# A change to a kernel

A Trainium2 kernel in raw Bass. Each change is traced through the code before it is run; then its result is given, and at the end why.

## The inputs

From the reference program:

~~~python
kernel_name = 'mk_prb_d1_jaxref_r4_e641d0'
_drawn_inputs = setup_inputs
def setup_inputs(seed: int=0):
    np.random.seed(seed)
    _w = jnp.asarray
    def _L0_attn_setup():
        import jax, jax.numpy as jnp
        import numpy as np
        B, S, H, NH = (1, 1024, 256, 16)
        DH = H // NH
        def _split_heads(x):
            b, s, h = x.shape
            return jnp.transpose(x.reshape(b, s, NH, DH), (0, 2, 1, 3))
        key = jax.random.key(seed)
        ks = jax.random.split(key, 9)
        sc = 0.02
        return {'queries': jax.random.normal(ks[0], (B, S, H), jnp.float32), 'keys': jax.random.normal(ks[1], (B, S, H), jnp.float32), 'values': jax.random.normal(ks[2], (B, S, H), jnp.float32), 'Wq_w': jax.random.normal(ks[3], (H, H), jnp.float32) * sc, 'Wq_b': jax.random.normal(ks[4], (H,), jnp.float32) * sc, 'Wk_w': jax.random.normal(ks[5], (H, H), jnp.float32) * sc, 'Wk_b': jax.random.normal(ks[6], (H,), jnp.float32) * sc, 'Wv_w': jax.random.normal(ks[7], (H, H), jnp.float32) * sc, 'Wv_b': jax.random.normal(ks[8], (H,), jnp.float32) * sc}
    _L0_attn_in = _L0_attn_setup()
    def _L0_ffn_setup():
        import jax, jax.numpy as jnp
        import numpy as np
        MAX_VAL = 100.0
        key = jax.random.key(seed)
        k1, k2, k3 = jax.random.split(key, 3)
        B, S, D_IN, D_OUT = (4, 2048, 256, 256)
        x = jax.random.normal(k1, (B, S, D_IN), dtype=jnp.float32)
        weights = jax.random.normal(k2, (D_OUT, D_IN), dtype=jnp.float32)
        scale = jnp.ones((D_OUT,), dtype=jnp.float32)
        bias = jax.random.normal(k3, (D_OUT,), dtype=jnp.float32)
        return {'x': x, 'weights': weights, 'scale': scale, 'bias': bias}
    _L0_ffn_in = _L0_ffn_setup()
    _d = {'L0_attn_queries': _L0_attn_in['queries'], 'L0_attn_keys': _L0_attn_in['keys'], 'L0_attn_values': _L0_attn_in['values'], 'L0_attn_Wq_w': _L0_attn_in['Wq_w'], 'L0_attn_Wq_b': _L0_attn_in['Wq_b'], 'L0_attn_Wk_w': _L0_attn_in['Wk_w'], 'L0_attn_Wk_b': _L0_attn_in['Wk_b'], 'L0_attn_Wv_w': _L0_attn_in['Wv_w'], 'L0_attn_Wv_b': _L0_attn_in['Wv_b'], 'L0_ffn_weights': _L0_ffn_in['weights'], 'L0_ffn_scale': _L0_ffn_in['scale'], 'L0_ffn_bias': _L0_ffn_in['bias']}
    _x0 = _d['L0_attn_queries']
    _d['L0_attn_queries'] = jax.random.normal(jax.random.fold_in(jax.random.key(seed), 1), (16, 1024, 256), dtype=_x0.dtype)
    del _x0
    return _d
def setup_inputs(seed=0):
    import zlib
    import numpy as np
    out = dict(_drawn_inputs(seed))
    spreads = {'L0_ffn_scale': (1.0, 0.2)}
    factors = {'L0_attn_keys': 8.0,
     'L0_attn_values': 8.0,
     'L0_attn_Wq_w': 8.0,
     'L0_attn_Wq_b': 8.0,
     'L0_attn_Wk_w': 8.0,
     'L0_attn_Wk_b': 55.889,
     'L0_attn_Wv_w': 8.0,
     'L0_attn_Wv_b': 64.0}
    for name, (base, spread) in spreads.items():
        noise = np.random.default_rng([zlib.crc32(name.encode()), seed]).standard_normal(out[name].shape)
        drawn = base * np.exp(spread * noise) if base else spread * noise
        out[name] = jnp.asarray(drawn.astype(out[name].dtype))
    for name, factor in factors.items():
        out[name] = (out[name] * factor).astype(out[name].dtype)
    return out
~~~

## The kernel

This version passes the check below. Parts that the changes do not touch are left out, as marked.

~~~python
from contextlib import ExitStack
import concourse.bass as bass
from concourse import mybir
FP32 = mybir.dt.float32
BF16 = mybir.dt.bfloat16
FP32R = mybir.dt.float32r
ALU = mybir.AluOpType
ACT = mybir.ActivationFunctionType
AX = mybir.AxisListType
def attention_block(nc: bass.Bass, x, keys_t, values_t, wq_t, bq, wk_t, bk, wv_t, bv, wf_t, scale, bias, out):
    P = 128
    NB, S, H = x.shape
    T = keys_t.shape[1]
    NH = 16
    DH = H // NH
    EPS = 1e-5
    LIMIT = 100.0
    BANK = 512
    IC = H // P
    HALF = NH // 2
    GROUP = 4
    J = H * 4 // S * 4
    NST = S // P
    NTH = T // BANK
    NTC = T // P
    NA = S // BANK
    TERMS = (0, 0, 1)
    KTERMS = (0, 1, 0)
    KS = len(TERMS) * DH
    MROWS = 3
    KM = KS + MROWS
    SIDES = 2
    SIDE = P // SIDES
    PAIRS = HALF // SIDES
    LOADS = SIDES * 2 * len(TERMS) * 16
    QUADS = HALF // GROUP * NA * (NTC // 2)
    UNITS = QUADS * GROUP
    DUOS = UNITS // 2
    TILES = HALF * NST * NTH
    EXP_SCALE = float(DH) ** -0.5
    ctx = ExitStack()
    with ctx:
        def sb(name, shape, dt):
            return ctx.enter_context(nc.sbuf_tensor(name, shape, dt))
        def sem(name):
            return ctx.enter_context(nc.semaphore(name))
        recip_dram = nc.dram_tensor("recip", (HALF, S), FP32, kind="Internal").ap()
# ... lines 48 to 52 left out
        probs = sb("probs", [P, 2 * GROUP, 2 * BANK], FP32)
        parts = sb("parts", [P, 2, 2, S], FP32)
        parts_r = parts[:, :, :, :].bitcast(FP32R)
        proj = sb("proj", [P, 2, BANK], FP32)
        mrows = sb("mrows", [MROWS * HALF, S], FP32)
        xin = sb("xin", [P, NA, J, H], FP32)
        xn = sb("xn", [P, NA, J, H], FP32)
        xnT = sb("xnT", [P, NA, IC, BANK], FP32)
        dense = sb("dense", [P, NA, 2, BANK], FP32)
        base_new = sb("base_new", [P, NA, J * H], FP32)
        base_cur = sb("base_cur", [P, NA, J * H], FP32)
        taken = sb("taken", [P, 2, BANK], FP32)
        fin = sb("fin", [P, 2, S], FP32)
        wq_sb = sb("wq_sb", [P, IC, H], FP32)
        wf_sb = sb("wf_sb", [P, IC, H], FP32)
        bias_parts = sb("bias_parts", [3, H], BF16)
        bias_ones = sb("bias_ones", [3, P], BF16)
        sums = sb("sums", [HALF * S // P, P], FP32)
        ident = sb("ident", [P, P], FP32)
        identb = sb("identb", [P, P], BF16)
# ... lines 73 to 86 left out
        ones_row = vones[0:1, 0, 0:HALF, :, 1]
# ... lines 88 to 90 left out
        wv_sb = probs[:, 4, BANK:2 * BANK].rearrange("p (c o) -> p c o", c=IC)
        wft_sb = probs[:, 5, 0:BANK].rearrange("p (c o) -> p c o", c=IC)
        sign_sb = probs[:, 5, BANK:2 * BANK].rearrange("p (c o) -> p c o", c=IC)
        key_proj = [dense[:, a, :, :] for a in range(NTH)]
        key_parts = [base_cur[:, :, :], fin[:, :, :]]
        key_parts_r = [part.bitcast(FP32R) for part in key_parts]
        scale_row = probs[0:1, 6, 0:H]
        bv_row = probs[0:1, 6, H:2 * H]
        bias_row = probs[0:1, 6, 2 * H:3 * H]
        bias_hml = probs[0:1, 7, 0:2 * H].bitcast(BF16).rearrange("o (k c) -> o k c", c=H)
        score_ps = [ctx.enter_context(nc.psum_tensor(f"score_ps{i}", [P, 2 * BANK], FP32)) for i in range(2)]
        value_ps = ctx.enter_context(nc.psum_tensor("value_ps", [P, BANK], FP32))
        RING = 3
        ring = [ctx.enter_context(nc.psum_tensor(f"ring{i}", [P, BANK], FP32)) for i in range(RING)]
        s_id = sem("s_id")
        s_ones = sem("s_ones")
# ... lines 107 to 109 left out
        s_wq = sem("s_wq")
# ... lines 111 to 113 left out
        s_ks = sem("s_ks")
        s_kd = sem("s_kd")
        s_vp = sem("s_vp")
        s_vr = sem("s_vr")
        s_sc = sem("s_sc")
        s_bs = sem("s_bs")
        s_bd = sem("s_bd")
        s_sg = sem("s_sg")
        s_ws = sem("s_ws")
        s_xin = sem("s_xin")
# ... lines 124 to 127 left out
        s_xn = sem("s_xn")
        s_xT = sem("s_xT")
        s_xTc = sem("s_xTc")
# ... lines 131 to 133 left out
        s_split = sem("s_split")
        s_load = [[sem(f"s_load{i}{g}") for g in range(2)] for i in range(2)]
        s_f = sem("s_f")
        s_dense = sem("s_dense")
        s_clip = sem("s_clip")
        s_nrm = sem("s_nrm")
        s_base = sem("s_base")
        s_badd = sem("s_badd")
# ... lines 142 to 148 left out
        s_rows = [sem(f"s_rows{i}") for i in range(2)]
# ... lines 150 to 161 left out
        def wait(eng, s, value):
            if not (isinstance(value, int) and value <= 0):
                eng.wait_ge(s, value)
        def quad_of(q):
            return q // (NA * NTC // 2), q // (NTC // 2) % NA, q % (NTC // 2)
        def unit_of(u):
            g, a, tp = quad_of(u // GROUP)
            return 2 * g + u % 2, a, 2 * tp + u % GROUP // 2
        def ring_order(jobs, first):
            return [(*job, (first + n) % RING) for n, job in enumerate(jobs)]
        AHEAD = ([("turn", a, 0) for a in range(NA)] + [("project", a, i) for a in range(NA) for i in range(2)]
                 + [("dense", a, i) for a in range(NA) for i in range(2)])
        AHEAD_DUOS = [1, 3, 5, 7, 10, 12, 15, 18, 21, 24]
        LEAD = 48
        ROWS_DUO = 22
        RECIP_UNIT = 14
        KEY_JOBS = ring_order([(n // 2, n % 2) for n in range(2 * NTH)], 0)
        SCALE_BANK = len(KEY_JOBS) % RING
        VALUE_JOBS = ring_order([(n,) for n in range(NTC // 2)], len(KEY_JOBS) + 1)
# ... lines 181 to 183 left out
        def duo_maxima(d):
            return [(LEAD + 4 * d + k, (4 * d + k + (d > ROWS_DUO)) % RING) for k in range(4)]
        ROWS_BANK = 4 * (ROWS_DUO + 1) % RING
        def duo_job(d):
            return (AHEAD[AHEAD_DUOS.index(d)], AHEAD_DUOS.index(d)) if d in AHEAD_DUOS else (None, None)
        def score_tile(u, ahead):
            return (u + (sum(2 * d + 1 <= u for d in AHEAD_DUOS) if ahead else 0)) % 2
        def place(b, hh, n):
            if n >= TILES:
                if hh == 1 and isinstance(b, int) and b == NB - 1:
                    return None
                b, hh, n = (b, 1, n - TILES) if hh == 0 else (b + 1, 0, n - TILES)
            pair, st, th, side = n // (SIDES * NST * NTH), n // (SIDES * NTH) % NST, n // SIDES % NTH, n % SIDES
            return b, hh, side, pair, st, th
        def run(eng, half_step):
            half_step(0, 0, True, None, None, True, False)
            half_step(0, 1, True, (0, 0), None, False, True)
            with eng.Fori(1, NB - 1) as b:
                half_step(b, 0, True, (b - 1, 1), (b - 1, 0), True, False)
                half_step(b, 1, True, (b, 0), (b - 1, 1), False, True)
            half_step(NB - 1, 0, True, (NB - 2, 1), (NB - 2, 0), False, False)
            half_step(NB - 1, 1, True, (NB - 1, 0), (NB - 2, 1), False, False)
            half_step(NB, 0, False, (NB - 1, 1), (NB - 1, 0), False, False)
            half_step(NB, 1, False, None, (NB - 1, 1), False, False)
        block = ctx.enter_context(nc.Block())
        @block.sync
        def _(sp):
            def load_x(b):
                sp.dma_start(xin[:, :, :, :], x[b].rearrange("(a p j) c -> p a j c", p=P, j=J)).then_inc(s_xin, 16)
            def stack_keys(oc):
                for side in range(SIDES):
                    for r, term in enumerate(KTERMS):
                        row = side * SIDE + r * DH
                        sp.dma_start(kstack_f[row:row + DH, oc * PAIRS:(oc + 1) * PAIRS, :],
                                     key_parts[term][side * SIDE:(side + 1) * SIDE, oc, :]).then_inc(s_kd, 16)
            def fixed(value):
                return value if isinstance(value, int) else sp.to_reg(value)
            def pack_sums(b, hh):
                first, second = fixed((b * 4 + hh * 2 + 2) * 32), fixed((b * 4 + hh * 2 + 2) * 32)
                sp.wait_ge(s_gather[0], first)
                sp.wait_ge(s_gather[1], second)
                sp.dma_start(sums[:, :], fin[0:P:DH, 1, :]).then_inc(s_pack, 16)
            def spread_reciprocals(b, hh):
                sp.wait_ge(s_rec, b * 2 + hh + 1)
                sp.dma_start(recip_dram.rearrange("h (c s) -> (h c) s", s=P), sums[:, :]).then_inc(s_keep, 16)
                sp.wait_ge(s_keep, (b * 2 + hh + 1) * 16)
                sp.dma_start(fin[:, 1, :], recip_dram.unsqueeze(1).broadcast_to([HALF, DH, S])).then_inc(s_spread, 16)
            def load_queries(b, hh, g):
                for side in range(SIDES):
                    for pair in (2 * g, 2 * g + 1):
                        for r, term in enumerate(TERMS):
                            row = side * SIDE + r * DH
                            sp.dma_start(qstack_f[hh][row:row + DH, pair, :],
                                         parts[side * SIDE + pair:(side + 1) * SIDE:PAIRS, term, hh, :]
                                         ).then_inc(s_load[hh][g], 16)
            def gather(b, hh, a):
                before, now = fixed((b * 2 + hh) * 16), fixed(b * 8 + hh * 4 + a + 1)
                if a == 0:
                    wait(sp, s_out, before)
                sp.wait_ge(s_taken, now)
                g = a // NA
                for side in range(SIDES):
                    row = side * SIDE + g * 2 * DH
                    sp.dma_start(fin[row:row + 2 * DH, :, (a % NA) * BANK:(a % NA + 1) * BANK],
                                 taken[side * SIDE:(side + 1) * SIDE, a % 2, :]).then_inc(s_gather[a % 2], 16)
# ... lines 249 to 252 left out
            sp.dma_start(wft_sb, wf_t.rearrange("(c p) o -> p c o", p=P)).then_inc(s_wf, 16)
            sp.dma_start(scale_row, scale).then_inc(s_wf, 16)
            sp.dma_start(bias_row, bias).then_inc(s_wf, 16)
            sp.dma_start(wq_sb[:, :, :], wq_t.rearrange("(c p) o -> p c o", p=P)).then_inc(s_wq, 16)
            sp.dma_start(bq_sb[:, :], bq).then_inc(s_wq, 16)
            sp.dma_start(vals_sb, values_t.rearrange("(c p) t -> p c t", p=P)).then_inc(s_wv, 16)
            sp.dma_start(wv_sb, wv_t.rearrange("(c p) o -> p c o", p=P)).then_inc(s_wv, 16)
            sp.dma_start(bv_row, bv).then_inc(s_wv, 16)
            sp.wait_ge(s_bs, 4)
            sp.dma_start(bias_parts[:, :], bias_hml[:, 0:3, :]).then_inc(s_bd, 16)
            sp.wait_ge(s_ks, NA)
            sp.wait_ge(s_ones, 3)
            for oc in range(2):
                stack_keys(oc)
            sp.wait_ge(s_split, NA)
            load_queries(0, 0, 0)
            sp.wait_ge(s_kd, 2 * SIDES * len(KTERMS) * 16)
            def scored(b, hh, units):
                now = fixed((b * 2 + hh) * UNITS + units)
                sp.wait_ge(s_scores, now)
            def half_step(b, hh, now, att, last, prep, ahead):
                if now:
                    if last:
                        scored(*last, UNITS)
                    load_queries(b, hh, 1)
                if last:
                    gather(*last, 3)
                    pack_sums(*last)
                if prep:
                    sp.wait_ge(s_badd, b * 4 + 4)
                    load_x(b + 1)
                if last:
                    spread_reciprocals(*last)
                    fb, fh = last
                    result = out[fb].rearrange("(f p j) c -> f p (j c)", f=2, p=P)[fh]
                    sp.wait_ge(s_res, fb * 2 + fh + 1)
                    sp.dma_start(result, fin[:, 1, :]).then_inc(s_out, 16)
                if now and hh == 1:
                    sp.wait_ge(s_badd, b * 4 + 4)
                    sp.dma_start(base_cur[:, :, :], base_new[:, :, :]).then_inc(s_bcopy, 16)
                if att:
                    gather(*att, 0)
                if now and hh == 0:
                    if att:
                        scored(*att, UNITS // 2)
                    load_queries(b, 1, 0)
                if ahead:
                    sp.wait_ge(s_split, b * NA + 2 * NA)
                    scored(*att, UNITS // 2)
                    load_queries(b + 1, 0, 0)
                if att:
                    gather(*att, 1)
                if now:
                    sp.wait_ge(s_mrow, b * 2 + hh + 1)
                    for side in range(SIDES):
                        sp.dma_start(qstack_f[hh][side * SIDE + KS:side * SIDE + KM, :, :],
                                     mrows[side * MROWS * PAIRS:(side + 1) * MROWS * PAIRS, :]
                                     ).then_inc(s_rows[hh], 16)
                if att:
                    gather(*att, 2)
# ... lines 313 to 315 left out
        def _(pe):
            users, tile_users = [], []
            def bank(b, n, s, per, k, shift=0):
                if len(users) >= RING:
                    s0, per0, k0, shift0 = users[-RING]
                    wait(pe, s0, (b + shift0) * per0 + k0)
                assert n == len(users) % RING
                users.append((s, per, k, shift))
                return ring[n]
            def tile(b, n, s, per, k, shift=0):
                if len(tile_users) >= 2:
                    s0, per0, k0, shift0 = tile_users[-2]
                    wait(pe, s0, (b + shift0) * per0 + k0)
                assert n == len(tile_users) % 2
                tile_users.append((s, per, k, shift))
                return score_ps[n]
# ... lines 332 to 371 left out
            def turn_maxima(b, hh, to):
                ps = bank(b, to, s_mrow, 2, hh + 1)
                pe.wait_ge(s_ms, b * 2 + hh + 1)
                rows = ps[0:MROWS * HALF, :].bitcast(BF16)
                for st in range(NST):
                    mm = pe.transpose(rows[:, st * P:(st + 1) * P], mparts[:, st, :, :, :], identb[:, :])
                mm.then_inc(s_mT, 1)
            def next_batch(b, kind, a, i, to):
                if kind == "turn":
                    ps = tile(b, to, s_xTc, 2, a + 1, 1)
                    pe.wait_ge(s_xn, (b + 1) * NA + a + 1)
                    for ic in range(IC):
                        for j in range(J):
                            mm = pe.transpose(ps[:, ic * BANK + j * P:ic * BANK + (j + 1) * P],
                                              xn[:, a, j, ic * P:(ic + 1) * P], ident[:, :])
                    mm.then_inc(s_xT, 1)
                elif kind == "project":
                    ps = tile(b, to, s_qr, 4, a * 2 + i + 1, 1)
                    pe.wait_ge(s_xTc, (b + 1) * NA + a + 1)
                    for ic in range(IC):
                        mm = pe.matmul(ps[:, 0:BANK], wq_sb[:, ic, i * P:(i + 1) * P], xnT[:, a, ic, :],
                                       start=(ic == 0), stop=(ic == IC - 1))
                    mm.then_inc(s_q, 1)
                else:
                    ps = tile(b, to, s_dense, 4, a * 2 + i + 1, 1)
                    for j in range(2):
                        dst = ps[:, j * H:(j + 1) * H]
                        pe.matmul(dst, bias_ones[:, :], bias_parts[:, :], start=True, stop=False)
                        for ic in range(IC):
                            col = (i * 2 + j) * P
                            mm = pe.matmul(dst, xnT[:, a, ic, col:col + P], wf_sb[:, ic, :],
                                           start=False, stop=(ic == IC - 1))
                    mm.then_inc(s_f, 1)
            pe.wait_ge(s_wk, 48)
            for n, (a, oc, to) in enumerate(KEY_JOBS):
                ps = bank(-1, to, s_kr, 0, n + 1)
                for ic in range(IC):
                    mm = pe.matmul(ps[:, :], wk_sb[:, ic, oc * P:(oc + 1) * P],
                                   keys_sb[:, ic, a * BANK:(a + 1) * BANK],
                                   start=(ic == 0), stop=(ic == IC - 1))
                mm.then_inc(s_kp, 1)
            pe.wait_ge(s_id, 6)
            pe.wait_ge(s_wf, 48)
            ps = bank(-1, SCALE_BANK, s_ws, 0, 1)
            pe.matmul(ps[:, 0:H], ones_row, scale_row, start=True, stop=True).then_inc(s_sc, 1)
            pe.wait_ge(s_wq, 32)
            for n, job in enumerate(AHEAD):
                if job == ("dense", 0, 0):
                    pe.wait_ge(s_bd, 16)
                    pe.wait_ge(s_ones, 3)
                    pe.wait_ge(s_ws, 1)
                next_batch(-1, *job, n % 2)
            pe.wait_ge(s_wv, 48)
            for n, to in VALUE_JOBS:
# ... lines 426 to 437 left out
            def half_step(b, hh, now, att, last, prep, ahead):
                if hh == 0:
                    users[-RING:] = [(s, per, k, shift - 1) for s, per, k, shift in users[-RING:]]
                    tile_users[-2:] = [(s, per, k, shift - 1) for s, per, k, shift in tile_users[-2:]]
                for d in range(DUOS):
                    most = duo_maxima(d)
                    job, n = duo_job(d)
                    if att:
                        scores(b, hh, att, 2 * d, score_tile(2 * d, ahead))
                    if ahead and job:
                        next_batch(b, *job, (2 * d + 1 + n) % 2)
                    if att:
                        scores(b, hh, att, 2 * d + 1, score_tile(2 * d + 1, ahead))
                    if now:
                        for n, to in most[:2]:
                            maxima(b, hh, n, to)
                    if last if d < 2 else att:
                        weigh(*(last if d < 2 else att), (d // 2 - 1) % QUADS, d % 2)
                    if now:
                        for n, to in most[2:]:
                            maxima(b, hh, n, to)
                        if d == ROWS_DUO:
                            turn_maxima(b, hh, ROWS_BANK)
            run(pe, half_step)
        @block.scalar
        def _(act):
            def exponentials(b, hh, u, src):
                q = u // GROUP
                if u % GROUP == 0:
                    wait(act, s_pv, b * 2 * QUADS + hh * QUADS + q - 1)
                act.wait_ge(s_scores, b * 2 * UNITS + hh * UNITS + u + 1)
                nc.scalar.activation(probs[:, q % 2 * GROUP + u % GROUP, :], score_ps[src][:, :],
                                     ACT.Exp, scale=EXP_SCALE).then_inc(s_probs, 1)
            def take(b, hh, a):
                wait(act, s_gather[a % 2], (b * 4 + hh * 2 + a // 2) * 32)
                act.wait_ge(s_pv, b * 2 * QUADS + hh * QUADS + 4 * a + 4)
                nc.scalar.activation(taken[:, a % 2, :], value_ps[:, :], ACT.Copy).then_inc(s_taken, 1)
            def take_rows(b, hh):
                act.wait_ge(s_mT, b * 2 + hh + 1)
                wait(act, s_rows[1 - hh], (b + hh) * 32)
                nc.scalar.activation(mrows[:, :], ring[ROWS_BANK][0:MROWS * HALF, :].bitcast(BF16),
                                     ACT.Copy).then_inc(s_mrow, 1)
            def take_job(b, kind, a, i, src):
                if kind == "turn":
                    wait(act, s_f, (b + 1) * 4)
                    act.wait_ge(s_xT, (b + 1) * NA + a + 1)
                    nc.scalar.activation(xnT[:, a, :, :], score_ps[src][:, :].rearrange("p (c s) -> p c s", c=IC),
                                         ACT.Copy).then_inc(s_xTc, 1)
                elif kind == "project":
                    if i == 0:
                        wait(act, s_split, (b + 1) * NA + a)
                    act.wait_ge(s_q, (b + 1) * 4 + a * 2 + i + 1)
                    nc.scalar.activation(proj[:, i, :], score_ps[src][:, 0:BANK], ACT.Relu,
                                         bias=bq_sb[:, i:i + 1]).then_inc(s_qr, 1)
                else:
                    if a == 0 and i == 0:
                        wait(act, s_badd, (b + 1) * 4)
                    act.wait_ge(s_f, (b + 1) * 4 + a * 2 + i + 1)
                    nc.scalar.activation(dense[:, a, i, :], score_ps[src][:, 0:BANK], ACT.Copy).then_inc(s_dense, 1)
            act.wait_ge(s_wk, 48)
            for n, (a, oc, src) in enumerate(KEY_JOBS):
                act.wait_ge(s_kp, n + 1)
                nc.scalar.activation(key_proj[a][:, oc, :], ring[src][:, :], ACT.Relu,
                                     bias=bk_sb[:, oc:oc + 1]).then_inc(s_kr, 1)
            act.wait_ge(s_wq, 32)
            for n, job in enumerate(AHEAD):
                if job == ("dense", 0, 0):
                    act.wait_ge(s_ks, NTH)
                take_job(-1, *job, n % 2)
            act.wait_ge(s_id, 6)
            for n, src in VALUE_JOBS:
                act.wait_ge(s_vp, n + 1)
                nc.scalar.activation(vones[:, 2 * n:2 * n + 2, :, :, 0],
                                     ring[src][:, :].rearrange("p (i h d) -> p i h d", i=2, d=DH),
                                     ACT.Relu).then_inc(s_vr, 1)
            def half_step(b, hh, now, att, last, prep, ahead):
                for d in range(DUOS):
                    job, n = duo_job(d)
                    if att:
                        exponentials(*att, 2 * d, score_tile(2 * d, ahead))
                    if ahead and job:
                        take_job(b, *job, (2 * d + 1 + n) % 2)
                    if att:
                        exponentials(*att, 2 * d + 1, score_tile(2 * d + 1, ahead))
                    if last and d == 1:
                        take(*last, 3)
                    if att and d % 8 == 1 and d > 1:
                        take(*att, d // 8 - 1)
                    if now and d == ROWS_DUO:
                        take_rows(b, hh)
            run(act, half_step)
        @block.vector
        def _(dve):
            def reduce_bank(b, hh, n, src):
                where = place(b, hh, n)
                if where is None:
                    return
                side, pair, st, th = where[2:]
                h = side * PAIRS + pair
                dve.wait_ge(s_mm, b * 2 * TILES + hh * TILES + n + 1)
                nc.vector.tensor_reduce(mx[:, st, h, th:th + 1], ring[src][:, :], AX.X, ALU.max).then_inc(s_mx, 1)
# ... lines 539 to 553 left out
            def statistics(b, a, j):
                if (a, j) == (0, 0):
                    dve.wait_ge(s_xin, (b + 1) * 16 + 16)
                nc.vector.bn_stats(stats[:, a, j, :], xin[:, a, j, :]).then_inc(s_stats, 1)
            def aggregate(a, j):
                nc.vector.bn_aggr(meanvar[:, a, j, :], stats[:, a, j, :]).then_inc(s_mv, 1)
            def reciprocals(b, hh):
                dve.wait_ge(s_pack, (b * 2 + hh + 1) * 16)
                nc.vector.reciprocal(sums[:, :], sums[:, :]).then_inc(s_rec, 1)
            def split_keys(a):
                high, low = (part[:, :, a * BANK:(a + 1) * BANK] for part in key_parts_r)
                dve.wait_ge(s_kr, 2 * a + 2)
                nc.vector.tensor_copy(high, key_proj[a]).then_inc(s_kc, 1)
                dve.wait_ge(s_kc, a + 1)
                nc.vector.tensor_tensor(low, key_proj[a], key_parts[0][:, :, a * BANK:(a + 1) * BANK],
                                        ALU.subtract).then_inc(s_ks, 1)
            nc.vector.memset(bias_ones[:, :], 1.0).then_inc(s_ones, 1)
            nc.vector.memset(kstack_f[:, 0:PAIRS, :], 1.0).then_inc(s_ones, 1)
            ROW_TILES = [(a, j) for a in range(NA) for j in range(J)]
            for a, j in ROW_TILES:
                statistics(-1, a, j)
            dve.wait_ge(s_stats, len(ROW_TILES))
            for a, j in ROW_TILES:
                aggregate(a, j)
            dve.wait_ge(s_wf, 48)
            nc.vector.tensor_scalar(sign_sb, wft_sb, 0.0, 2.0, ALU.is_ge, ALU.mult).then_inc(s_sg, 1)
            parts_bf = [bias_hml[:, k, :] for k in range(3)]
            nc.vector.tensor_copy(parts_bf[0], bias_row).then_inc(s_bs, 1)
            dve.wait_ge(s_bs, 1)
            nc.vector.tensor_tensor(bias_row, bias_row, parts_bf[0], ALU.subtract).then_inc(s_bs, 1)
            dve.wait_ge(s_bs, 2)
            nc.vector.tensor_copy(parts_bf[1], bias_row).then_inc(s_bs, 1)
            dve.wait_ge(s_bs, 3)
            nc.vector.tensor_tensor(parts_bf[2], bias_row, parts_bf[1], ALU.subtract).then_inc(s_bs, 1)
            dve.wait_ge(s_sg, 1)
            nc.vector.tensor_scalar(sign_sb, sign_sb, 1.0, None, ALU.subtract).then_inc(s_sg, 1)
            dve.wait_ge(s_sg, 2)
            dve.wait_ge(s_sc, 1)
            scale_ps = ring[SCALE_BANK][:, 0:H]
            for ic in range(IC):
                ins = nc.vector.tensor_tensor(wf_sb[:, ic, :], scale_ps, sign_sb[:, ic, :], ALU.mult)
            ins.then_inc(s_ws, 1)
            for a in range(NTH):
                split_keys(a)
            dve.wait_ge(s_ks, NTH)
            for n in range(LEAD):
                reduce_bank(-1, 1, TILES + n, n % RING)
            def half_step(b, hh, now, att, last, prep, ahead):
                for d in range(DUOS):
                    if prep and d == 17:
                        dve.wait_ge(s_stats, (b + 2) * 8)
                    if now:
                        for n, src in duo_maxima(d):
                            reduce_bank(b, hh, n, src)
                            if n == TILES - 1:
                                split_maxima(b, hh)
                    if last and d == RECIP_UNIT // 2:
                        reciprocals(*last)
                    if prep and 9 <= d < 17:
                        statistics(b, *ROW_TILES[d - 9])
                    if prep and 17 <= d < 21:
                        for a, j in ROW_TILES[2 * (d - 17):2 * (d - 17) + 2]:
                            aggregate(a, j)
            run(dve, half_step)
        @block.gpsimd
        def _(pool):
            def tt(dst, in0, in1, op):
                return nc.gpsimd.tensor_tensor(dst, in0, in1, op)
            ones_block = C_ONE.broadcast_to([P, 2 * BANK]).rearrange("p (o s) -> p o s", o=2)
            def root(b, a):
# ... lines 624 to 640 left out
                tt(r, r, newton[:, :], ALU.mult).then_inc(s_rc, 1)
                pool.wait_ge(s_rc, step + 7)
                tt(m, meanvar[:, a, :, 0], mone, ALU.mult).then_inc(s_rc, 1)
                pool.wait_ge(s_rc, step + 8)
                tt(m, m, r, ALU.mult).then_inc(s_rstd, 1)
            def normalise(b, a):
                if a == 0:
                    wait(pool, s_base, (b + 1) * NA)
                    wait(pool, s_xT, (b + 1) * NA)
                pool.wait_ge(s_rstd, (b + 1) * NA + a + 1)
                tt(xn[:, a, 0, :], xin[:, a, 0, :], rstd[:, a, 0:1].broadcast_to([P, H]), ALU.mult).then_inc(s_nrm, 1)
                pool.wait_ge(s_nrm, (b + 1) * NA + a + 1)
                tt(xn[:, a, 0, :], xn[:, a, 0, :], shift[:, a, 0:1].broadcast_to([P, H]), ALU.add)
                for j in range(1, J):
                    ins = nc.gpsimd.tensor_scalar(xn[:, a, j, :], xin[:, a, j, :], rstd[:, a, j:j + 1],
                                                  shift[:, a, j:j + 1], ALU.mult, ALU.add)
                ins.then_inc(s_xn, 1)
            def split_queries(b, a):
                if a == 0:
                    for hh in range(2):
                        for g in range(2):
                            wait(pool, s_load[hh][g], (b + 1) * LOADS)
                cols = slice(a * BANK, (a + 1) * BANK)
                pool.wait_ge(s_qr, (b + 1) * 4 + a * 2 + 2)
                tt(parts_r[:, 0, :, cols], proj[:, :, :], ones_block, ALU.mult).then_inc(s_qc, 1)
                pool.wait_ge(s_qc, (b + 1) * 2 + a + 1)
                tt(parts_r[:, 1, :, cols], proj[:, :, :], parts[:, 0, :, cols], ALU.subtract).then_inc(s_split, 1)
            def base(b):
                wait(pool, s_bcopy, (b + 1) * 16)
                for a in range(NA):
                    pool.wait_ge(s_xn, (b + 1) * NA + a + 1)
                    pool.wait_ge(s_dense, (b + 1) * 4 + 2 * a + 1)
                    tt(base_new[:, a, :], xin[:, a, :, :].rearrange("p j c -> p (j c)"),
                       xn[:, a, :, :].rearrange("p j c -> p (j c)"), ALU.add).then_inc(s_base, 1)
                    for i in range(2):
                        k = (b + 1) * 4 + a * 2 + i + 1
                        nc.gpsimd.tensor_scalar(dense[:, a, i, :], dense[:, a, i, :], LIMIT, -LIMIT,
                                                ALU.min, ALU.max).then_inc(s_clip, 1)
                        if i == 0:
                            pool.wait_ge(s_base, (b + 1) * NA + a + 1)
                            pool.wait_ge(s_dense, k + 1)
                        pool.wait_ge(s_clip, k)
                        part = base_new[:, a, i * BANK:(i + 1) * BANK]
                        tt(part, part, dense[:, a, i, :], ALU.add).then_inc(s_badd, 1)
            def finish(b, hh):
                pool.wait_ge(s_spread, (b * 2 + hh + 1) * 16)
                tt(fin[:, 0, :], fin[:, 0, :], fin[:, 1, :], ALU.mult).then_inc(s_norm, 1)
                pool.wait_ge(s_norm, b * 2 + hh + 1)
                pool.wait_ge(s_bcopy, b * 16 + 16)
                tt(fin[:, 1, :].rearrange("p (a q j) -> p a q j", a=NA, j=J),
                   base_cur[:, hh, :].rearrange("p (a q j) -> p a q j", a=NA, j=J),
                   fin[:, 0, :].rearrange("p (a j q) -> p a q j", a=NA, j=J), ALU.add).then_inc(s_res, 1)
# ... lines 693 to 705 left out
            for a in range(NA):
                normalise(-1, a)
            for a in range(NA):
                split_queries(-1, a)
            base(-1)
            def half_step(b, hh, now, att, last, prep, ahead):
                if ahead:
                    split_queries(b, 0)
                if last:
                    finish(*last)
                if prep:
                    for a in range(NA):
                        root(b, a)
                    for a in range(NA):
                        normalise(b, a)
                if ahead:
                    split_queries(b, 1)
                    base(b)
            run(pool, half_step)
def kernel(**inputs):
# ... lines 726 to 728 left out
    def head_order(a):
        return a.reshape(4, 4, 16, *a.shape[1:]).swapaxes(1, 2).reshape(a.shape)
# ... lines 731 to 747 left out
    args = [nc.dram_tensor(k, v.shape, mybir.dt.from_np(v.dtype), kind="ExternalInput").ap() for k, v in arrays.items()]
    out = nc.dram_tensor("out", g["attn_queries"].shape, FP32, kind="ExternalOutput").ap()
# ... lines 750 to 752 left out
~~~

## The check

Each version is built for the chip and then run in the instruction-level simulator with its race detector on. The run must end, and the outputs must be finite and agree with the reference within bounds. A version can fail by a data race, a semaphore race, a deadlock, NaN or inf, wrong values, a read of memory that it has not written, or a refusal by the build. The simulator fills memory that was never written with NaN and refuses most reads of bytes that still belong to an earlier tile.

## Change 1, to the kernel above

~~~diff
--- before.py
+++ after.py
@@ -54,19 +54,22 @@
         parts = sb("parts", [P, 2, 2, S], FP32)
         parts_r = parts[:, :, :, :].bitcast(FP32R)
         proj = sb("proj", [P, 2, BANK], FP32)
-        mrows = sb("mrows", [MROWS * HALF, S], FP32)
+        mrows = proj[0:MROWS * HALF, :, :].rearrange("p o s -> p (o s)")
         xin = sb("xin", [P, NA, J, H], FP32)
         xn = sb("xn", [P, NA, J, H], FP32)
-        xnT = sb("xnT", [P, NA, IC, BANK], FP32)
-        dense = sb("dense", [P, NA, 2, BANK], FP32)
+        turned = proj
+        xnT_high = sb("xnT_high", [P, NA, IC, BANK], FP32R)
+        xnT_low = sb("xnT_low", [P, NA, IC, BANK], FP32R)
+        xnT_high_f = xnT_high[:, :, :, :].bitcast(FP32)
+        dense = sb("dense", [P, 2, BANK], FP32)
         base_new = sb("base_new", [P, NA, J * H], FP32)
         base_cur = sb("base_cur", [P, NA, J * H], FP32)
         taken = sb("taken", [P, 2, BANK], FP32)
         fin = sb("fin", [P, 2, S], FP32)
-        wq_sb = sb("wq_sb", [P, IC, H], FP32)
-        wf_sb = sb("wf_sb", [P, IC, H], FP32)
-        bias_parts = sb("bias_parts", [3, H], BF16)
-        bias_ones = sb("bias_ones", [3, P], BF16)
+        wq_high = sb("wq_high", [P, IC, H], FP32R)
+        wq_low = sb("wq_low", [P, IC, H], FP32R)
+        wf_sb = sb("wf_sb", [P, IC, H], FP32R)
+        affine = sb("affine", [P, 2, H], FP32)
         sums = sb("sums", [HALF * S // P, P], FP32)
         ident = sb("ident", [P, P], FP32)
         identb = sb("identb", [P, P], BF16)
@@ -91,13 +94,13 @@
         wv_sb = probs[:, 4, BANK:2 * BANK].rearrange("p (c o) -> p c o", c=IC)
         wft_sb = probs[:, 5, 0:BANK].rearrange("p (c o) -> p c o", c=IC)
         sign_sb = probs[:, 5, BANK:2 * BANK].rearrange("p (c o) -> p c o", c=IC)
-        key_proj = [dense[:, a, :, :] for a in range(NTH)]
+        wq_sb = probs[:, 6, BANK:2 * BANK].rearrange("p (c o) -> p c o", c=IC)
+        key_proj = [base_new[:, a, :].rearrange("p (o t) -> p o t", o=2) for a in range(NTH)]
         key_parts = [base_cur[:, :, :], fin[:, :, :]]
         key_parts_r = [part.bitcast(FP32R) for part in key_parts]
-        scale_row = probs[0:1, 6, 0:H]
-        bv_row = probs[0:1, 6, H:2 * H]
-        bias_row = probs[0:1, 6, 2 * H:3 * H]
-        bias_hml = probs[0:1, 7, 0:2 * H].bitcast(BF16).rearrange("o (k c) -> o k c", c=H)
+        scale_row = probs[0:1, 7, 0:H]
+        bv_row = probs[0:1, 7, H:2 * H]
+        bias_row = probs[0:1, 7, 2 * H:3 * H]
         score_ps = [ctx.enter_context(nc.psum_tensor(f"score_ps{i}", [P, 2 * BANK], FP32)) for i in range(2)]
         value_ps = ctx.enter_context(nc.psum_tensor("value_ps", [P, BANK], FP32))
         RING = 3
@@ -116,8 +119,10 @@
         s_vp = sem("s_vp")
         s_vr = sem("s_vr")
         s_sc = sem("s_sc")
-        s_bs = sem("s_bs")
-        s_bd = sem("s_bd")
+        s_wh = sem("s_wh")
+        s_xs = sem("s_xs")
+        s_xh = sem("s_xh")
+        s_aff = sem("s_aff")
         s_sg = sem("s_sg")
         s_ws = sem("s_ws")
         s_xin = sem("s_xin")
@@ -253,15 +258,13 @@
             sp.dma_start(wft_sb, wf_t.rearrange("(c p) o -> p c o", p=P)).then_inc(s_wf, 16)
             sp.dma_start(scale_row, scale).then_inc(s_wf, 16)
             sp.dma_start(bias_row, bias).then_inc(s_wf, 16)
-            sp.dma_start(wq_sb[:, :, :], wq_t.rearrange("(c p) o -> p c o", p=P)).then_inc(s_wq, 16)
+            sp.dma_start(wq_sb, wq_t.rearrange("(c p) o -> p c o", p=P)).then_inc(s_wq, 16)
             sp.dma_start(bq_sb[:, :], bq).then_inc(s_wq, 16)
             sp.dma_start(vals_sb, values_t.rearrange("(c p) t -> p c t", p=P)).then_inc(s_wv, 16)
             sp.dma_start(wv_sb, wv_t.rearrange("(c p) o -> p c o", p=P)).then_inc(s_wv, 16)
             sp.dma_start(bv_row, bv).then_inc(s_wv, 16)
-            sp.wait_ge(s_bs, 4)
-            sp.dma_start(bias_parts[:, :], bias_hml[:, 0:3, :]).then_inc(s_bd, 16)
             sp.wait_ge(s_ks, NA)
-            sp.wait_ge(s_ones, 3)
+            sp.wait_ge(s_ones, 2)
             for oc in range(2):
                 stack_keys(oc)
             sp.wait_ge(s_split, NA)
@@ -387,19 +390,26 @@
                     mm.then_inc(s_xT, 1)
                 elif kind == "project":
                     ps = tile(b, to, s_qr, 4, a * 2 + i + 1, 1)
-                    pe.wait_ge(s_xTc, (b + 1) * NA + a + 1)
+                    pe.wait_ge(s_xs, (b + 1) * NA + a + 1)
+                    cols = slice(i * P, (i + 1) * P)
                     for ic in range(IC):
-                        mm = pe.matmul(ps[:, 0:BANK], wq_sb[:, ic, i * P:(i + 1) * P], xnT[:, a, ic, :],
-                                       start=(ic == 0), stop=(ic == IC - 1))
+                        pe.matmul(ps[:, 0:BANK], wq_high[:, ic, cols], xnT_high[:, a, ic, :],
+                                  start=(ic == 0), stop=False)
+                        pe.matmul(ps[:, 0:BANK], wq_high[:, ic, cols], xnT_low[:, a, ic, :],
+                                  start=False, stop=False)
+                        mm = pe.matmul(ps[:, 0:BANK], wq_low[:, ic, cols], xnT_high[:, a, ic, :],
+                                       start=False, stop=(ic == IC - 1))
                     mm.then_inc(s_q, 1)
                 else:
                     ps = tile(b, to, s_dense, 4, a * 2 + i + 1, 1)
+                    pe.wait_ge(s_xs, (b + 1) * NA + a + 1)
                     for j in range(2):
                         dst = ps[:, j * H:(j + 1) * H]
-                        pe.matmul(dst, bias_ones[:, :], bias_parts[:, :], start=True, stop=False)
+                        rows = slice((i * 2 + j) * P, (i * 2 + j + 1) * P)
                         for ic in range(IC):
-                            col = (i * 2 + j) * P
-                            mm = pe.matmul(dst, xnT[:, a, ic, col:col + P], wf_sb[:, ic, :],
+                            pe.matmul(dst, xnT_high[:, a, ic, rows], wf_sb[:, ic, :],
+                                      start=(ic == 0), stop=False)
+                            mm = pe.matmul(dst, xnT_low[:, a, ic, rows], wf_sb[:, ic, :],
                                            start=False, stop=(ic == IC - 1))
                     mm.then_inc(s_f, 1)
             pe.wait_ge(s_wk, 48)
@@ -413,13 +423,11 @@
             pe.wait_ge(s_id, 6)
             pe.wait_ge(s_wf, 48)
             ps = bank(-1, SCALE_BANK, s_ws, 0, 1)
-            pe.matmul(ps[:, 0:H], ones_row, scale_row, start=True, stop=True).then_inc(s_sc, 1)
-            pe.wait_ge(s_wq, 32)
+            pe.matmul(ps[:, 0:H], ones_row, scale_row, start=True, stop=True)
+            pe.matmul(ps[:, H:2 * H], ones_row, bias_row, start=True, stop=True).then_inc(s_sc, 1)
+            pe.wait_ge(s_wh, 2)
+            pe.wait_ge(s_sg, 2)
             for n, job in enumerate(AHEAD):
-                if job == ("dense", 0, 0):
-                    pe.wait_ge(s_bd, 16)
-                    pe.wait_ge(s_ones, 3)
-                    pe.wait_ge(s_ws, 1)
                 next_batch(-1, *job, n % 2)
             pe.wait_ge(s_wv, 48)
             for n, to in VALUE_JOBS:
@@ -474,26 +482,34 @@
                 nc.scalar.activation(taken[:, a % 2, :], value_ps[:, :], ACT.Copy).then_inc(s_taken, 1)
             def take_rows(b, hh):
                 act.wait_ge(s_mT, b * 2 + hh + 1)
+                wait(act, s_split, (b + hh + 1) * NA)
                 wait(act, s_rows[1 - hh], (b + hh) * 32)
                 nc.scalar.activation(mrows[:, :], ring[ROWS_BANK][0:MROWS * HALF, :].bitcast(BF16),
                                      ACT.Copy).then_inc(s_mrow, 1)
             def take_job(b, kind, a, i, src):
                 if kind == "turn":
-                    wait(act, s_f, (b + 1) * 4)
+                    if a == 0:
+                        wait(act, s_split, (b + 1) * NA)
+                        wait(act, s_rows[0], (b + 1) * 32)
+                        wait(act, s_rows[1], b * 32)
+                    else:
+                        act.wait_ge(s_xs, (b + 1) * NA + a)
                     act.wait_ge(s_xT, (b + 1) * NA + a + 1)
-                    nc.scalar.activation(xnT[:, a, :, :], score_ps[src][:, :].rearrange("p (c s) -> p c s", c=IC),
+                    nc.scalar.activation(turned[:, :, :], score_ps[src][:, :].rearrange("p (c s) -> p c s", c=IC),
                                          ACT.Copy).then_inc(s_xTc, 1)
                 elif kind == "project":
                     if i == 0:
-                        wait(act, s_split, (b + 1) * NA + a)
+                        if a == 0:
+                            act.wait_ge(s_xs, (b + 2) * NA)
+                        else:
+                            act.wait_ge(s_split, (b + 1) * NA + a)
                     act.wait_ge(s_q, (b + 1) * 4 + a * 2 + i + 1)
                     nc.scalar.activation(proj[:, i, :], score_ps[src][:, 0:BANK], ACT.Relu,
                                          bias=bq_sb[:, i:i + 1]).then_inc(s_qr, 1)
                 else:
-                    if a == 0 and i == 0:
-                        wait(act, s_badd, (b + 1) * 4)
+                    wait(act, s_badd, (b + 1) * 4 + a * 2 + i - 1)
                     act.wait_ge(s_f, (b + 1) * 4 + a * 2 + i + 1)
-                    nc.scalar.activation(dense[:, a, i, :], score_ps[src][:, 0:BANK], ACT.Copy).then_inc(s_dense, 1)
+                    nc.scalar.activation(dense[:, i, :], score_ps[src][:, 0:BANK], ACT.Copy).then_inc(s_dense, 1)
             act.wait_ge(s_wk, 48)
             for n, (a, oc, src) in enumerate(KEY_JOBS):
                 act.wait_ge(s_kp, n + 1)
@@ -501,8 +517,6 @@
                                      bias=bk_sb[:, oc:oc + 1]).then_inc(s_kr, 1)
             act.wait_ge(s_wq, 32)
             for n, job in enumerate(AHEAD):
-                if job == ("dense", 0, 0):
-                    act.wait_ge(s_ks, NTH)
                 take_job(-1, *job, n % 2)
             act.wait_ge(s_id, 6)
             for n, src in VALUE_JOBS:
@@ -567,7 +581,6 @@
                 dve.wait_ge(s_kc, a + 1)
                 nc.vector.tensor_tensor(low, key_proj[a], key_parts[0][:, :, a * BANK:(a + 1) * BANK],
                                         ALU.subtract).then_inc(s_ks, 1)
-            nc.vector.memset(bias_ones[:, :], 1.0).then_inc(s_ones, 1)
             nc.vector.memset(kstack_f[:, 0:PAIRS, :], 1.0).then_inc(s_ones, 1)
             ROW_TILES = [(a, j) for a in range(NA) for j in range(J)]
             for a, j in ROW_TILES:
@@ -577,22 +590,16 @@
                 aggregate(a, j)
             dve.wait_ge(s_wf, 48)
             nc.vector.tensor_scalar(sign_sb, wft_sb, 0.0, 2.0, ALU.is_ge, ALU.mult).then_inc(s_sg, 1)
-            parts_bf = [bias_hml[:, k, :] for k in range(3)]
-            nc.vector.tensor_copy(parts_bf[0], bias_row).then_inc(s_bs, 1)
-            dve.wait_ge(s_bs, 1)
-            nc.vector.tensor_tensor(bias_row, bias_row, parts_bf[0], ALU.subtract).then_inc(s_bs, 1)
-            dve.wait_ge(s_bs, 2)
-            nc.vector.tensor_copy(parts_bf[1], bias_row).then_inc(s_bs, 1)
-            dve.wait_ge(s_bs, 3)
-            nc.vector.tensor_tensor(parts_bf[2], bias_row, parts_bf[1], ALU.subtract).then_inc(s_bs, 1)
             dve.wait_ge(s_sg, 1)
-            nc.vector.tensor_scalar(sign_sb, sign_sb, 1.0, None, ALU.subtract).then_inc(s_sg, 1)
-            dve.wait_ge(s_sg, 2)
+            nc.vector.tensor_scalar(wf_sb[:, :, :], sign_sb, 1.0, None, ALU.subtract).then_inc(s_sg, 1)
+            dve.wait_ge(s_wq, 32)
+            nc.vector.tensor_copy(wq_high[:, :, :], wq_sb).then_inc(s_wh, 1)
+            dve.wait_ge(s_wh, 1)
+            nc.vector.tensor_tensor(wq_low[:, :, :], wq_sb, wq_high[:, :, :].bitcast(FP32),
+                                    ALU.subtract).then_inc(s_wh, 1)
             dve.wait_ge(s_sc, 1)
-            scale_ps = ring[SCALE_BANK][:, 0:H]
-            for ic in range(IC):
-                ins = nc.vector.tensor_tensor(wf_sb[:, ic, :], scale_ps, sign_sb[:, ic, :], ALU.mult)
-            ins.then_inc(s_ws, 1)
+            nc.vector.tensor_copy(affine[:, :, :], ring[SCALE_BANK][:, :].rearrange("p (k c) -> p k c", c=H)
+                                  ).then_inc(s_ws, 1)
             for a in range(NTH):
                 split_keys(a)
             dve.wait_ge(s_ks, NTH)
@@ -646,7 +653,6 @@
             def normalise(b, a):
                 if a == 0:
                     wait(pool, s_base, (b + 1) * NA)
-                    wait(pool, s_xT, (b + 1) * NA)
                 pool.wait_ge(s_rstd, (b + 1) * NA + a + 1)
                 tt(xn[:, a, 0, :], xin[:, a, 0, :], rstd[:, a, 0:1].broadcast_to([P, H]), ALU.mult).then_inc(s_nrm, 1)
                 pool.wait_ge(s_nrm, (b + 1) * NA + a + 1)
@@ -655,6 +661,17 @@
                     ins = nc.gpsimd.tensor_scalar(xn[:, a, j, :], xin[:, a, j, :], rstd[:, a, j:j + 1],
                                                   shift[:, a, j:j + 1], ALU.mult, ALU.add)
                 ins.then_inc(s_xn, 1)
+            def split_turned(b, a):
+                rows = xin[:, a, :, :].rearrange("p j c -> p (j c)")
+                pool.wait_ge(s_xT, (b + 1) * NA + a + 1)
+                tt(rows, rows, xn[:, a, :, :].rearrange("p j c -> p (j c)"), ALU.add).then_inc(s_base, 1)
+                pool.wait_ge(s_base, (b + 1) * NA + a + 1)
+                pool.wait_ge(s_xTc, (b + 1) * NA + a + 1)
+                if a == 0:
+                    wait(pool, s_f, (b + 1) * 4)
+                tt(xnT_high[:, a, :, :], turned[:, :, :], ones_block, ALU.mult).then_inc(s_xh, 1)
+                pool.wait_ge(s_xh, (b + 1) * NA + a + 1)
+                tt(xnT_low[:, a, :, :], turned[:, :, :], xnT_high_f[:, a, :, :], ALU.subtract).then_inc(s_xs, 1)
             def split_queries(b, a):
                 if a == 0:
                     for hh in range(2):
@@ -666,22 +683,40 @@
                 pool.wait_ge(s_qc, (b + 1) * 2 + a + 1)
                 tt(parts_r[:, 1, :, cols], proj[:, :, :], parts[:, 0, :, cols], ALU.subtract).then_inc(s_split, 1)
             def base(b):
+                scale, bias = (affine[:, k, :].unsqueeze(1).broadcast_to([P, 2, H]) for k in range(2))
+                parts_of_base = [(dense[:, k % 2, :], base_new[:, k // 2, k % 2 * BANK:(k % 2 + 1) * BANK],
+                                  xin[:, k // 2, k % 2 * 2:k % 2 * 2 + 2, :].rearrange("p j c -> p (j c)"))
+                                 for k in range(4)]
+                whole = (b + 1) * 4
+                def scaled(k):
+                    d = parts_of_base[k][0].rearrange("p (j c) -> p j c", c=H)
+                    pool.wait_ge(s_dense, whole + k + 1)
+                    if k > 0:
+                        pool.wait_ge(s_aff, whole * 2 + 2 * k)
+                    tt(d, d, scale, ALU.mult).then_inc(s_aff, 1)
+                def shifted(k):
+                    d = parts_of_base[k][0].rearrange("p (j c) -> p j c", c=H)
+                    pool.wait_ge(s_aff, whole * 2 + 2 * k + 1)
+                    tt(d, d, bias, ALU.add).then_inc(s_aff, 1)
+                def clipped(k):
+                    d = parts_of_base[k][0]
+                    nc.gpsimd.tensor_scalar(d, d, LIMIT, -LIMIT, ALU.min, ALU.max).then_inc(s_clip, 1)
+                def summed(k):
+                    d, part, rows = parts_of_base[k]
+                    pool.wait_ge(s_clip, whole + k + 1)
+                    tt(part, rows, d, ALU.add).then_inc(s_badd, 1)
                 wait(pool, s_bcopy, (b + 1) * 16)
-                for a in range(NA):
-                    pool.wait_ge(s_xn, (b + 1) * NA + a + 1)
-                    pool.wait_ge(s_dense, (b + 1) * 4 + 2 * a + 1)
-                    tt(base_new[:, a, :], xin[:, a, :, :].rearrange("p j c -> p (j c)"),
-                       xn[:, a, :, :].rearrange("p j c -> p (j c)"), ALU.add).then_inc(s_base, 1)
-                    for i in range(2):
-                        k = (b + 1) * 4 + a * 2 + i + 1
-                        nc.gpsimd.tensor_scalar(dense[:, a, i, :], dense[:, a, i, :], LIMIT, -LIMIT,
-                                                ALU.min, ALU.max).then_inc(s_clip, 1)
-                        if i == 0:
-                            pool.wait_ge(s_base, (b + 1) * NA + a + 1)
-                            pool.wait_ge(s_dense, k + 1)
-                        pool.wait_ge(s_clip, k)
-                        part = base_new[:, a, i * BANK:(i + 1) * BANK]
-                        tt(part, part, dense[:, a, i, :], ALU.add).then_inc(s_badd, 1)
+                scaled(0)
+                shifted(0)
+                for k in range(1, 4):
+                    scaled(k)
+                    clipped(k - 1)
+                    shifted(k)
+                    if k == 3:
+                        pool.wait_ge(s_aff, whole * 2 + 8)
+                    summed(k - 1)
+                clipped(3)
+                summed(3)
             def finish(b, hh):
                 pool.wait_ge(s_spread, (b * 2 + hh + 1) * 16)
                 tt(fin[:, 0, :], fin[:, 0, :], fin[:, 1, :], ALU.mult).then_inc(s_norm, 1)
@@ -706,10 +741,16 @@
             for a in range(NA):
                 normalise(-1, a)
             for a in range(NA):
+                split_turned(-1, a)
+            for a in range(NA):
                 split_queries(-1, a)
+            pool.wait_ge(s_ws, 1)
+            pool.wait_ge(s_ks, NTH)
             base(-1)
             def half_step(b, hh, now, att, last, prep, ahead):
                 if ahead:
+                    for a in range(NA):
+                        split_turned(b, a)
                     split_queries(b, 0)
                 if last:
                     finish(*last)
~~~

### Trace

1. The diff, hunk by hunk.
 - Buffers: `mrows` becomes partitions 0 to 23 of `proj`, and `turned` is `proj` too. `xnT` becomes `xnT_high` and `xnT_low`. `dense` shrinks to two slots. `wq_high`, `wq_low`, an FP32R `wf_sb` and `affine` are new. `bias_parts` and `bias_ones` go.
 - Views: `wq_sb` sits in `probs` slot 6, the rows in slot 7, `key_proj` in `base_new`.
 - Semaphores: `s_bs` and `s_bd` go; `s_wh`, `s_xs`, `s_xh` and `s_aff` come.
 - SP: the bias DMA goes and the `s_ones` wait drops to 2.
 - PE: project has three products per `ic`, dense two; the bias row is a second matmul into `SCALE_BANK`.
 - ACT: new waits in `take_rows` and `take_job`.
 - DVE: splits `wq`, puts signs in `wf_sb`, copies `affine`.
 - Pool: `split_turned` is new, `base` is rewritten, `normalise` loses its `s_xT` wait.

2. Constants. NB=16, S=1024, H=256, J=4, NA=2, IC=2, and T=1024 gives NTH=2 and NTC=8. QUADS=8//4·2·4=16, UNITS=64, DUOS=32, TILES=128. `ROWS_DUO` is 22. The ahead jobs fall on duos 1, 3 (turn), 5, 7, 10, 12 (project), 15, 18, 21, 24 (dense).

3. Space. Removed per partition: 4096+8192+8192+2048+2048+512+256 = 25344 bytes. Added: 16384+4096+6144+2048 = 28672. Growth is 3328 bytes; the whole total cannot be formed because several allocations are left out. Nothing printed shows an overflow.

4. Prologue operands. Does PE read `wf_sb` or `wq_high` too early? DVE writes `wf_sb` with the second `s_sg` increment and the two `wq` parts with `s_wh` 1 and 2. PE has `pe.wait_ge(s_wh, 2)` and `pe.wait_ge(s_sg, 2)` before the job loop. `wq_low` is computed after `dve.wait_ge(s_wh, 1)`. Both matmul operands are FP32R, the outputs lie in PSUM, and Pool's new operands all lie in SBUF.

5. `SCALE_BANK` takes two single matmuls with `start=True` on disjoint columns. By the Trainium skill's PSUM page, the second clears bits but not data, and neither half accumulates afterwards. The increment is on the second, and matmuls complete in order. DVE reads after `s_sc` 1 and Pool reads `affine` after `s_ws` 1.

6. `key_proj` in `base_new`: ACT writes it, DVE reads it in `split_keys`, and Pool first overwrites it in `summed(0)` of `base(-1)`. Before that stands `pool.wait_ge(s_ks, NTH)`, so both readers are done.

7. `xin` is now updated in place. `split_turned` waits `s_xT` (b+1)*2+a+1; PE transposed only after `s_xn`, so Pool's normalisation is complete, and the statistics precede it through the meanvar chain. `summed` reads `xin` after `s_base` was waited. The next `load_x` waits `s_badd` b*4+4. The wait removed from `normalise` is covered, since `s_base` now increments only after `s_xT`.

8. `turned` and `proj` in sequence, trip b=1, hh=1. Turn 0 waits `s_split` 4, `s_rows[0]` 64, `s_rows[1]` 32: queries split, the row DMAs of (1,0) and (0,1) landed. Turn 1 waits `s_xs` 5, after the low part of turn 0. Project (0,0) waits `s_xs` 6. Project (1,0) waits `s_split` 5. Every overwrite has its reader's completion. `xnT_high` is guarded by `s_f` 8 before batch 2's first write.

9. `dense` slots, same trip. Job k waits `s_badd` 8+k-1, so slot k%2 was summed two jobs ago. Can Pool and ACT lock? `summed(0)` runs before `scaled(2)`, and `summed(1)` before `scaled(3)`; ACT's third job needs 9 and its fourth 10, which are those two. In `base`, `scaled(k)` waits the previous shift, and `clipped(3)` follows the wait for 8 `s_aff` counts. No cycle is found there.

10. `mrows` overlay. `take_rows` now has `wait(act, s_split, (b + hh + 1) * NA)`. At (0,0) it needs 2, supplied by the prologue. At (0,1) it needs 4: `split_queries(0, 0)` and `split_queries(0, 1)` run in the same half step because `ahead` is true. At (1,0) it needs 4, already there. At (1,1), 6, supplied in that half step. Does the last batch keep this pattern?

11. `s_split` increments once per `split_queries` call. The prologue makes 2 calls. `run` gives `ahead=True` at (0,1) and at (b,1) in `Fori(1, NB - 1)`, that is b=1 to 14, since b=15 is spelled out after the loop. That is 15 half steps with 2 calls each. The total is 2+30 = 32.

12. The end of `run`: `half_step(NB - 1, 0, True, ..., False, False)` calls `take_rows(15, 0)`, which needs (15+0+1)*2 = 32 and passes. Then `half_step(NB - 1, 1, True, (NB - 1, 0), (NB - 2, 1), False, False)` has `now` true, so at d=22 ACT runs `if now and d == ROWS_DUO: take_rows(b, hh)`. The wait value is (15+1+1)*2 = 34. `ahead` is false, so Pool calls no `split_queries`, and 32 is final. `wait` skips only values of zero or less.

13. Could a left-out line raise `s_split`? The printed prologue and loop waits count it at exactly two per batch, for instance `sp.wait_ge(s_split, b * NA + 2 * NA)`; every printed increment is in `split_queries`. The left-out split_maxima is called twice per batch, at hh 0 as well, and an increment there would upset those counts.

14. Consequence: ACT stops before the `s_mrow` increment to 32. SP waits at `sp.wait_ge(s_mrow, b * 2 + hh + 1)` = 32, PE stops when it needs a later exponential or the row bank, and the last results are never written.

15. Weighing. The other new accesses traced are ordered, and no race, uninitialised read or illegal operand was found in printed lines. kernel, maxima, root, scores, split_maxima and weigh are partly left out and not relied on. The fault in step 12 is certain on every schedule: a wait for 34 on a semaphore that ends at 32. The forecast is a hang in the last batch's second half step.

Verdict before the run: it deadlocks (chance of passing: 3 in 100).

### Result

The version deadlocked.

~~~text
DeadlockException: Deadlock detected!
simulate(): machine quiescent with 43 timeline(s) still parked — deadlock:
  core 0 I-447: parked on SemWait { wait: SyncWait { sync_type: semaphore, id: 148, ant_name: Some("s_mrow"), wait_mode: sem_ge_imm, wait_value: Some(32), wait_reg: None }, receive_overhead_ns: 0 }
  core 0 I-4940: parked on SemWait { wait: SyncWait { sync_type: semaphore, id: 152, ant_name: Some("s_probs"), wait_mode: sem_ge_imm, wait_value: Some(1967), wait_reg: None }, receive_overhead_ns: 29 }
  core 0 I-6625: parked on SemWait { wait: SyncWait { sync_type: semaphore, id: 131, ant_name: Some("s_split"), wait_mode: sem_ge_imm, wait_value: Some(34), wait_reg: None }, receive_overhead_ns: 4 }
  core 0 I-9080: parked on SemWait { wait: SyncWait { sync_type: semaphore, id: 155, ant_name: Some("
~~~

## Trying a fix

Step 12 already found this fault. I-6625, parked on `s_split` at 34, is ACT in `take_rows(15, 1)`; I-447, at `s_mrow` 32, is SP behind it. The `s_probs` wait for 1967 is likely PE's. The message is cut after that.

~~~diff
--- before.py
+++ after.py
@@ -483,5 +483,6 @@
             def take_rows(b, hh):
                 act.wait_ge(s_mT, b * 2 + hh + 1)
-                wait(act, s_split, (b + hh + 1) * NA)
+                splits = NB * NA if isinstance(b, int) and b == NB - 1 else (b + hh + 1) * NA
+                wait(act, s_split, splits)
                 wait(act, s_rows[1 - hh], (b + hh) * 32)
                 nc.scalar.activation(mrows[:, :], ring[ROWS_BANK][0:MROWS * HALF, :].bitcast(BF16),
~~~

The last batch now waits for 32, the final count, in both half steps. No projection writes `proj` there, so 32 covers every split that reads it. Earlier waits are unchanged, and inside `Fori` `b` is no integer, so the old expression stands. Space is unchanged. The run had reached batch 15, which speaks for the other waits; the remaining risk is the final half steps and wrong values that the hang hid. Chance of passing: 88 in 100.

The patched version passed the check.

The pass confirms that 32 is enough in the last half step and that the check finds no second fault behind the hang; it does not show the same on a chip, where the patched version was not run. The patch cures the fault: no projection writes `proj` in the last batch, so 32 covers every split. It gives up no overlap and no part of the change.

## Why change 1 failed

A wait for at least a count ends only if the program's increments bring the semaphore to that count. The rule comes from the code and the message. The Trainium skill's page on debugging hangs lists unsatisfiable semaphore waits as a cause, so a chip would hang too (not run). Before the change `mrows` had its own buffer, and `take_rows` had no wait on `s_split`.

The trace in hindsight. The forecast was right, by the real cause: steps 10 to 12 decided it, by running `run` to its end, and step 14 foresaw SP's wait at `s_mrow` 32 and, if the `s_probs` wait is PE's, PE's wait for a later exponential. Step 13 inferred from the loop's other waits that left-out lines add no `s_split` increment; the reported wait and the repair, which alters only that wait's value, agree with that. The pass of the patched version supports the orderings of steps 4 to 9 in the simulator, and shows that the space total, which step 3 left open, fits.

To carry over. When a new wait takes its count from a formula in the loop indices, count the increments through every step, the peeled last ones included, since the producer may be off there while the consumer still runs.
